# A change to a kernel

A Trainium2 kernel in Tile. Each change is traced through the code before it is run; then its result is given, and at the end why.

## The inputs

The reference program's inputs, by name, type and shape:

~~~text
L0_attn_x: float32 [8, 1024, 256]
L0_attn_w_qkv: float32 [768, 256]
L0_attn_w_proj: float32 [256, 256]
L0_attn_b_proj: float32 [256]
L0_ffn_gate_w: float32 [16, 256]
L0_ffn_gate_b: float32 [16]
L0_ffn_We1: float32 [16, 256, 128]
L0_ffn_be1: float32 [16, 128]
L0_ffn_We2: float32 [16, 128, 256]
L0_ffn_be2: float32 [16, 256]
L0_ffn_We3: float32 [16, 256, 128]
L0_ffn_be3: float32 [16, 128]
L0_ffn_ws1: float32 [256, 256]
L0_ffn_bs1: float32 [256]
L0_ffn_ws2: float32 [256, 256]
L0_ffn_bs2: float32 [256]
L0_ffn_ws3: float32 [256, 256]
L0_ffn_bs3: float32 [256]
~~~

## The kernel

This version passes the check below. Parts that the changes do not touch are left out, as marked.

~~~python
from contextlib import ExitStack
from functools import partial
import concourse.bass as bass
import concourse.tile as tile
from concourse import mybir
from concourse.ap import dram_disjoint_views
from concourse.masks import make_identity
from concourse._compat import with_exitstack
F32 = mybir.dt.float32
I32 = mybir.dt.int32
BF16 = mybir.dt.bfloat16
U32 = mybir.dt.uint32
AF = mybir.ActivationFunctionType
ALU = mybir.AluOpType
AX = mybir.AxisListType
PSUM = bass.MemoryType.PSUM
P = 128
BIG = 3.0e38
LN_EPS = 1e-5
ATTN_EPS = 1.1920928955078125e-07
@with_exitstack
def macaron_kernel(
# ... lines 23 to 34 left out
    ws2: bass.AP,
    ws3: bass.AP,
    bs2: bass.AP,
    bcol: bass.AP,
    out: bass.AP,
):
    nc = tc.nc
    B, N, D = x.shape
    E = wexp.shape[1]
    WROW = wexp.shape[2]
    HD = 16
    H = D // HD
    NT = N // P
    NC = D // P
    NS = ws1.shape[1] // P
    TB = 512
    TPB = TB // P
    NB = N // TB
    NG = 4
    EPG = E // NG
    T = B * N
    K = 2
    RB = 256
    NR = RB // P
    NBLK = (K * T) // RB + E - 1
    CAP = T + RB
    DR = D + 8
    SKIP = 1 << 24
    HT = TPB
    VL = 8
    N1 = ((T - N) * K - E * (RB - 1)) // RB // VL * VL
    NBH = -(-max(N1, NBLK - N1 + 1) // VL) * VL
    MB = T // RB
    USUAL = (K * T) // RB + E // 2 + 2
    GC = P // HT
    const = ctx.enter_context(tc.tile_pool(name="const", bufs=1))
    wp = ctx.enter_context(tc.tile_pool(name="weights", bufs=1))
    xpool = ctx.enter_context(tc.tile_pool(name="xres", bufs=4))
    big = ctx.enter_context(tc.tile_pool(name="big", bufs=3))
    mid = ctx.enter_context(tc.tile_pool(name="mid", bufs=3))
    rp = ctx.enter_context(tc.tile_pool(name="route", bufs=1))
    ps_h = ctx.enter_context(tc.tile_pool(name="ps_h", bufs=2, space=PSUM))
    ps_y = ctx.enter_context(tc.tile_pool(name="ps_y", bufs=2, space=PSUM))
    ps_m = ctx.enter_context(tc.tile_pool(name="ps_m", bufs=2, space=PSUM))
    x_v = x.rearrange("b (p j) d -> b p j d", p=P)
    out_v = out.rearrange("b (p j) d -> b p j d", p=P)
    xs_d = tc.dram_tile([E * CAP + RB, DR], F32, name="xs_d")
    xs_views = dram_disjoint_views(xs_d, B * NT * K + E + 2)
    ys_d = tc.dram_tile([K * T, D], F32, name="ys_d")
    ys_views = dram_disjoint_views(ys_d, NBLK * NR)
    ys_v = ys_d.rearrange("(k b p j) d -> k b p j d", k=K, b=B, p=P)
    xk_d = [tc.dram_tile([P, NT, D], F32, name=f"xk_{b}") for b in range(B)]
    xt_d = [tc.dram_tile([NB, P, NC, TB], F32, name=f"xt_{b}") for b in range(B)]
    def load_x(b, src, pieces=1):
        xt = xpool.tile([P, NT, D], F32, tag="x", name=f"x_{b}")
        n = NT // pieces
        for i in range(pieces):
            nc.sync.dma_start(
                out=xt[:, i * n : (i + 1) * n, :], in_=src[:, i * n : (i + 1) * n, :]
            )
        return xt
    xs = {0: load_x(0, x_v[0], 4)}
    ws1_sb = wp.tile([P, NC, NS * P], F32, name="ws1_sb")
    ws3_sb = wp.tile([P, NC, NS * P], F32, name="ws3_sb")
    ws2_sb = wp.tile([P, NS, D], F32, name="ws2_sb")
    nc.sync.dma_start(out=ws1_sb[:], in_=ws1.rearrange("(c p) i -> p c i", p=P))
    nc.sync.dma_start(out=ws3_sb[:], in_=ws3.rearrange("(c p) i -> p c i", p=P))
    gwT = wp.tile([P, NC, GC], F32, name="gwT")
    nc.vector.memset(gwT[:], 0.0)
    nc.sync.dma_start(out=gwT[:, :, 0:E], in_=gate_wT.rearrange("(c p) e -> p c e", p=P))
    bc = const.tile([P, 2 * NS], F32, name="bc")
# ... lines 106 to 108 left out
    gb = const.tile([P, E], F32, name="gb")
    nc.sync.dma_start(out=gb[:], in_=gate_b.partition_broadcast(P))
    hb2 = const.tile([P, D], F32, name="hb2")
    nc.sync.dma_start(out=hb2[:], in_=bs2.partition_broadcast(P))
    nc.vector.tensor_scalar(hb2[:], hb2[:], 0.5, None, ALU.mult)
    bpj = const.tile([P, D], F32, name="bpj")
    nc.sync.dma_start(out=bpj[:], in_=b_proj.partition_broadcast(P))
    wall = wp.tile([P, E, WROW], F32, name="wall")
    wqk_sb = wp.tile([P, NC, 2 * D], F32, name="wqk_sb")
    wv_sb = wp.tile([P, NC, D], F32, name="wv_sb")
    wproj_sb = wp.tile([P, NC, D], F32, name="wproj_sb")
    def load_late_weights():
        for g in range(4):
            es = slice(g * E // 4, (g + 1) * E // 4)
            nc.sync.dma_start(out=wall[:, es, :], in_=wexp[:, es, :])
        nc.sync.dma_start(out=wqk_sb[:], in_=w_qkT.rearrange("(c p) f -> p c f", p=P))
        nc.sync.dma_start(out=wv_sb[:], in_=w_v.rearrange("(c p) f -> p c f", p=P))
        nc.sync.dma_start(out=wproj_sb[:], in_=w_projT.rearrange("(c p) f -> p c f", p=P))
    ident = const.tile([P, P], F32, name="ident")
    make_identity(nc, ident[:])
    eps_ln = const.tile([P, 1], F32, name="eps_ln")
    nc.gpsimd.memset(eps_ln[:], LN_EPS)
    early = rp.tile([P, 1], F32, tag="rstd", name="early", bufs=2)
    nc.scalar.activation(early[:], eps_ln[:], AF.Sqrt)
    def ramp(n, first, step, name):
        t = const.tile([P, n], F32, name=name)
        nc.gpsimd.iota(
            t[:], pattern=[[step, n]], base=first, channel_multiplier=0,
            allow_small_or_imprecise_dtypes=True,
        )
        return t
    rev = ramp(E, E, -1, "rev")
    eoff = ramp(E, 0, CAP, "eoff")
    iblk = ramp(NBH, 0, 1, "iblk")
    gm1 = ramp(NG, -1, 1, "gm1")
    before = const.tile([P, NG, NG], F32, name="before")
# ... lines 145 to 149 left out
    headmask = const.tile([P, P // HD, HD], F32, name="headmask")
# ... lines 151 to 160 left out
    ones = const.tile([P, P], F32, name="ones")
    nc.gpsimd.memset(ones[:], 1.0)
    ones_c = const.tile([P, P], BF16, name="ones_c")
    nc.gpsimd.memset(ones_c[:], 1.0)
    nlow = const.tile([P, P], BF16, name="nlow")
# ... lines 166 to 168 left out
        base=0, channel_multiplier=1,
    )
    scanm = const.tile([P, E, NT], F32, name="scanm")
    nc.gpsimd.memset(scanm[:], 1.0)
    nc.gpsimd.memset(scanm[:, :, 0:1], 0.0)
    cwh = [const.tile([P, NT, K], F32, name=f"cwh_{b}") for b in range(B)]
    def half(tag, shape, name, dtype=F32):
        bufs = {"xn": 8, "xnT": 6, "k": 2}[tag]
        return big.tile(shape, dtype, tag=tag, name=name, bufs=bufs)
    def layernorm(xt, name, res, width, parts=1):
        n = NT // parts
        for part in range(parts):
            mv = rp.tile([P, n, 2], F32, tag="mv", name=f"mv_{name}_{part}", bufs=2)
            for t in range(n):
                st = rp.tile([P, 6], F32, tag="st", name=f"st_{name}_{part}_{t}", bufs=4)
# ... lines 184 to 187 left out
            rstd = rp.tile([P, n], F32, tag="rstd", name=f"rstd_{name}_{part}", bufs=2)
            nc.scalar.activation(rstd[:], mv[:, :, 1], AF.Sqrt, bias=eps_ln[:])
            nc.vector.reciprocal(rstd[:], rstd[:])
            nmr = rp.tile([P, n], F32, tag="nmr", name=f"nmr_{name}_{part}", bufs=2)
# ... lines 192 to 204 left out
    def transposed(xns, name, res):
        for nb, xn in enumerate(xns):
            xnT = half("xnT", [P, NC, TB], f"xnT_{name}_{nb}")
            for c in range(NC):
                pt = ps_m.tile([P, TPB, P], F32, tag="m", name=f"pt_{name}_{nb}_{c}")
                for t in range(TPB):
                    nc.tensor.transpose(
                        pt[:, t, :], xn[:, t, c * P : (c + 1) * P], ident[:]
                    )
                nc.scalar.copy(xnT[:, c, :], pt.rearrange("p t n -> p (t n)"))
            res.append(xnT)
            yield
    def tile_of(halves, c, j):
        return halves[j // HT][:, c, (j % HT) * P : (j % HT + 1) * P]
    def pick_first_max(vals, n, name, oh):
        mx = rp.tile([P, NT], F32, tag="mx", name=f"mx_{name}")
# ... lines 221 to 231 left out
    def new_base(which):
        base = rp.tile([P, E], F32, tag="base", name=f"base_{which}", bufs=2)
        nc.gpsimd.tensor_copy(base[:], eoff[:])
        return base
    def route(base, which, b, xns, xnT, fine=False):
        name = f"{which}_{b}"
        pgT = ps_m.tile([P, NB, P], F32, tag="m", name=f"pgT_{name}")
# ... lines 239 to 246 left out
        gT = mid.tile([P, NB, P], F32, tag="hb", name=f"gT_{name}", bufs=2)
        nc.scalar.copy(gT[:], pgT[:])
        yield
        pgs = ps_m.tile([P, NT, GC], F32, tag="m", name=f"pg_{name}")
# ... lines 251 to 256 left out
        sm = rp.tile([P, NT], F32, tag="sm", name=f"sm_{name}")
        pr = rp.tile([P, NT, E], F32, tag="pr", name=f"pr_{name}")
# ... lines 259 to 269 left out
        sc = rp.tile([P, NT, E], F32, tag="sc", name=f"sc_{name}")
# ... lines 271 to 275 left out
        hi = rp.tile([P, npair], F32, tag="hi", name=f"hi_{name}")
        lo = rp.tile([P, npair], F32, tag="lo", name=f"lo_{name}")
# ... lines 278 to 280 left out
        lv = lo.rearrange("p (g two) -> p g two", two=2)
        gs = rp.tile([P, NT, NG], F32, tag="gs", name=f"gs_{name}")
        g2 = rp.tile([P, NT * NG], F32, tag="g2", name=f"g2_{name}")
        l2 = rp.tile([P, NT * NG], F32, tag="l2", name=f"l2_{name}")
# ... lines 285 to 291 left out
        cg = rp.tile([P, NT, NG, NG], F32, tag="cum", name=f"cg_{name}")
# ... lines 293 to 299 left out
        won = rp.tile([P, NT, NG], F32, tag="won", name=f"won_{name}")
        lost = rp.tile([P, NT, NG], F32, tag="lost", name=f"lost_{name}")
# ... lines 302 to 314 left out
        oh = rp.tile([P, NT, K, E], F32, tag="oh", name=f"oh_{name}")
        rest = rp.tile([P, NT, E], F32, tag="sel", name=f"rest_{name}")
# ... lines 317 to 320 left out
        sel = rp.tile([P, E, NT], BF16, tag="sel", name=f"sel_{name}")
        cum = rp.tile([P, E, NT], BF16, tag="cum", name=f"cum_{name}")
# ... lines 323 to 331 left out
        pr_ = ps_m.tile([P, E * NT + E], F32, tag="m", name=f"prk_{name}")
# ... lines 333 to 344 left out
        tmp2 = rp.tile([P, NT, K, E], F32, tag="tmp", name=f"tmpw_{name}")
# ... lines 346 to 348 left out
        cw = rp.tile([P, NT, K], F32, tag="cw", name=f"cw_{name}", bufs=2)
        nc.vector.tensor_reduce(cw[:], tmp2[:], axis=AX.X, op=ALU.add)
        nc.gpsimd.tensor_scalar(cwh[b][:], cw[:], 0.5, None, ALU.mult)
        rk = rp.tile([P, E, NT], F32, tag="sc", name=f"rk_{name}")
# ... lines 353 to 357 left out
        tmp = rp.tile([P, NT, K, E], F32, tag="tmp", name=f"tmp_{name}")
# ... lines 359 to 363 left out
        row = rp.tile([P, NT, K], F32, tag="row", name=f"row_{name}")
        nc.vector.tensor_reduce(row[:], tmp[:], axis=AX.X, op=ALU.add)
        rowi = rp.tile([P, NT, K], I32, tag="rowi", name=f"rowi_{name}", bufs=2)
        nc.vector.tensor_copy(rowi[:], row[:])
        yield
        for k in range(K):
            for nb in range(NB):
                xn = xns[nb]
                nc.gpsimd.iota(
                    xn[:, :, D:DR], pattern=[[1, HT], [0, DR - D]],
                    base=k * T + b * N + nb * HT, channel_multiplier=NT,
                    allow_small_or_imprecise_dtypes=True,
                )
                for t in range(HT):
                    j = nb * HT + t
                    v = xs_views[(b * NT + j) * K + k]
                    nc.gpsimd.indirect_dma_start(
                        out=v[:, :],
                        out_offset=bass.IndirectOffsetOnAxis(
                            ap=rowi[:, j, k : k + 1], axis=0
                        ),
                        in_=xn[:, t, :], in_offset=None,
                    )
                    if fine:
                        yield
                if not fine:
                    yield
    def counts(base, name):
        cnt = rp.tile([1, E], F32, tag="cnt", name=f"cnt_{name}", bufs=2)
        nc.vector.tensor_tensor(cnt[:], base[0:1, :], eoff[0:1, :], ALU.subtract)
        nc.vector.tensor_scalar(cnt[:], cnt[:], 1.0 / RB, None, ALU.mult)
        return cnt
    def whole(cnt, name, op):
        more = half("xn", [1, E, MB], f"more_{name}")
        nc.vector.tensor_tensor(
            more[:], cnt[:].unsqueeze(2).to_broadcast([1, E, MB]),
            iblk[0:1, 0:MB].unsqueeze(1).to_broadcast([1, E, MB]), op,
        )
        nblk = rp.tile([1, E], F32, tag="nb", name=f"nb_{name}")
        nc.vector.tensor_reduce(nblk[:], more[:], axis=AX.X, op=ALU.add)
        return nblk
    def listed(nblk, off, name, res):
        end = rp.tile([1, E], F32, tag="end", name=f"end_{name}")
        nc.vector.tensor_tensor_scan(end[:], ones[0:1, 0:E], nblk[:], 0.0, ALU.mult, ALU.add)
        after = half("xn", [1, NBH, E], f"after_{name}", BF16)
        nc.vector.tensor_tensor(
            after[:], iblk[0:1, :].unsqueeze(2).to_broadcast([1, NBH, E]),
            end[:].unsqueeze(1).to_broadcast([1, NBH, E]), ALU.is_ge,
        )
        ev = rp.tile([1, NBH], F32, tag="ev", name=f"ev_{name}")
        rv = rp.tile([1, NBH], F32, tag="rv", name=f"rv_{name}")
        ok = rp.tile([1, NBH], F32, tag="ok", name=f"ok_{name}")
        nc.vector.tensor_reduce(ev[:], after[:], axis=AX.X, op=ALU.add)
        yield
        step = nblk
        if off is not None:
            step = rp.tile([1, E], F32, tag="step", name=f"step_{name}")
            nc.vector.tensor_tensor(step[:], nblk[:], off[:], ALU.add)
            nc.vector.tensor_tensor(
                step[:, 0 : E - 1], step[:, 0 : E - 1], off[:, 1:E], ALU.subtract
            )
        nc.vector.tensor_tensor(
            after[:], after[:], step[:].unsqueeze(1).to_broadcast([1, NBH, E]), ALU.mult
        )
        nc.vector.tensor_reduce(rv[:], after[:], axis=AX.X, op=ALU.add)
        yield
        nc.vector.tensor_scalar(ok[:], ev[:], float(E), float(RB), ALU.is_lt, ALU.mult)
        nc.vector.tensor_tensor(rv[:], iblk[0:1, :], rv[:], ALU.subtract)
        if off is not None:
            nc.vector.tensor_tensor(
                rv[:], rv[:], off[:, 0:1].to_broadcast([1, NBH]), ALU.add
            )
        nc.vector.tensor_tensor(rv[:], rv[:], ok[:], ALU.mult)
        nc.vector.scalar_tensor_tensor(rv[:], ev[:], float(CAP), rv[:], ALU.mult, ALU.add)
        if off is not None:
            nc.vector.tensor_copy(rv[:, NBLK - N1 : NBLK - N1 + 1], end[:, E - 1 : E])
        rmap = rp.tile([1, NBH], I32, tag="rmap", name=f"rmap_{name}", bufs=2)
        nc.vector.tensor_copy(rmap[:], rv[:])
        nc.vector.tensor_scalar(ev[:], ev[:], float(E - 1), None, ALU.min)
        emap = rp.tile([1, NBH], I32, tag="emap", name=f"emap_{name}", bufs=2)
        nc.vector.tensor_copy(emap[:], ev[:])
        res.append((emap, rmap))
        yield
    def first_map(base, which):
        name = f"{which}a"
        cnt = counts(base, name)
        nc.vector.tensor_scalar(cnt[:], cnt[:], -1.0, None, ALU.add)
        nblk = whole(cnt, name, ALU.is_ge)
        maps = []
        for _ in listed(nblk, None, name, maps):
            pass
        end = rp.tile([1, E], F32, tag="done", name=f"done_{name}", bufs=2)
        nc.vector.tensor_tensor_scan(end[:], ones[0:1, 0:E], nblk[:], 0.0, ALU.mult, ALU.add)
        nc.vector.tensor_tensor(end[:], end[:], nblk[:], ALU.subtract)
        nc.vector.tensor_scalar(end[:], end[:], -1.0, float(N1), ALU.mult, ALU.add)
        nc.vector.tensor_scalar(end[:], end[:], 0.0, None, ALU.max)
        nc.vector.tensor_tensor(end[:], end[:], nblk[:], ALU.min)
        fill = half("xn", [P, NR, DR], f"fill_{which}")
        nc.gpsimd.memset(fill[:], 0.0)
        nc.gpsimd.memset(fill[:, :, D : D + 1], float(SKIP))
        return maps, end, fill
    def second_map(base, which, maps, done):
        name = f"{which}b"
        last = rp.tile([1, E], I32, tag="last", name=f"last_{which}")
        nc.vector.tensor_copy(last[:], base[0:1, :])
        nblk = whole(counts(base, name), name, ALU.is_gt)
        nc.vector.tensor_tensor(nblk[:], nblk[:], done[:], ALU.subtract)
        yield last
        yield from listed(nblk, done, name, maps)
    def fill_up(last, fill):
        v = xs_views[B * NT * K + E]
        nc.sync.dma_start(
            out=v[E * CAP : E * CAP + RB, :].rearrange("(p s) d -> p s d", s=NR), in_=fill[:]
        )
        for e in range(E):
            if e % VL == 0:
                _, lv = nc.values_load_multi_w_load_instructions(
                    last[0:1, e : e + VL], engines=[mybir.EngineType.SP],
                    min_val=0, max_val=E * CAP - RB,
                    skip_runtime_bounds_check_because="counts of rows are at most all tokens",
                )
            v = xs_views[B * NT * K + e]
            nc.sync.dma_start(
                out=v[bass.ds(lv[e % VL], RB), :].rearrange("(p s) d -> p s d", s=NR),
                in_=fill[:],
            )
            if e % 2:
                yield
    def behind(routing, base, which, maps, done, fill):
        for _ in range(7):
            next(routing)
            yield
        other = second_map(base, which, maps, done)
        last = next(other)
        yield
        fills = fill_up(last, fill)
        live = True
        while live:
            live = False
            for g in (routing, routing, other, fills):
                if next(g, StopIteration) is not StopIteration:
                    live = True
                    yield
    def blocks(maps, which, steps, between):
        ENG = mybir.EngineType
        W2 = 2 * NC * P + 2
        evals, rvals = {}, {}
        xg, b2c, wc, at, xgT, hh = {}, {}, {}, {}, {}, {}
        def values(g):
            if g * VL >= NBLK:
                return
            emap, rmap = maps[g * VL >= N1]
            o = g * VL % N1
            _, rvals[g] = nc.values_load_multi_w_load_instructions(
                rmap[0:1, o : o + VL], engines=[ENG.SP],
                min_val=0, max_val=E * CAP,
                skip_runtime_bounds_check_because="the lists hold such values only",
            )
            _, evals[g] = nc.values_load_multi_w_load_instructions(
                emap[0:1, o : o + VL], engines=[ENG.SP, ENG.DVE, ENG.PE],
                min_val=0, max_val=E - 1,
                skip_runtime_bounds_check_because="the lists hold such values only",
            )
        def rows(i):
            xg[i] = mid.tile([P, NR, DR], F32, tag="u1", name=f"xg_{which}_{i}", bufs=4)
            src = xs_views[B * NT * K + E + 1] if 0 < i < N1 else xs_d
            nc.sync.dma_start(
                out=xg[i][:],
                in_=src[bass.ds(rvals[i // VL][i % VL], RB), :].rearrange(
                    "(p s) d -> p s d", s=NR
                ),
            )
        def bias(i):
            b2c[i] = mid.tile([P, D], F32, tag="b2c", name=f"b2c_{which}_{i}", bufs=4)
            nc.sync.dma_start(
                out=b2c[i][:],
                in_=be2[bass.ds(evals[i // VL][i % VL], 1), :].to_broadcast([P, D]),
            )
        def weights(i):
            wc[i] = big.tile([P, W2], F32, tag="wc", name=f"wc_{which}_{i}", bufs=3)
            nc.vector.tensor_copy(
                wc[i][:].unsqueeze(1), wall[:, bass.ds(evals[i // VL][i % VL], 1), 0:W2]
            )
        def transpose(i):
            pt = ps_m.tile([P, NC, RB], F32, tag="m", name=f"pxg_{which}_{i}")
            for s in range(NR):
                for c in range(NC):
                    nc.tensor.transpose(
                        pt[:, c, s * P : (s + 1) * P], xg[i][:, s, c * P : (c + 1) * P],
                        ident[:],
                    )
            xgT[i] = mid.tile([P, NC, RB], F32, tag="u2", name=f"xgT_{which}_{i}", bufs=3)
            nc.scalar.copy(xgT[i][:], pt[:])
            at[i] = mid.tile([P, NR, 1], I32, tag="at", name=f"at_{which}_{i}", bufs=6)
            nc.vector.tensor_copy(at[i][:], xg[i][:, :, D : D + 1])
            xg.pop(i)
        def first(i):
            p1 = ps_h.tile([P, RB], F32, tag="p1", name=f"q1_{which}_{i}")
            p3 = ps_h.tile([P, RB], F32, tag="p3", name=f"q3_{which}_{i}")
            w, t = wc.pop(i), xgT.pop(i)
            for pt_, o in ((p1, 0), (p3, NC * P)):
                for c in range(NC):
                    nc.tensor.matmul(
                        pt_[:], w[:, o + c * P : o + (c + 1) * P], t[:, c, :],
                        start=(c == 0), stop=(c == NC - 1),
                    )
            h = mid.tile([P, RB], F32, tag="hb", name=f"hb_{which}_{i}", bufs=2)
            nc.scalar.activation(h[:], p1[:], AF.Silu, bias=w[:, W2 - 2 : W2 - 1])
            nc.vector.scalar_tensor_tensor(
                h[:], p3[:], w[:, W2 - 1 : W2], h[:], ALU.add, ALU.mult
            )
            hh[i] = h
        def second(i):
            py = ps_y.tile([P, NR, D], F32, tag="y", name=f"qy_{which}_{i}")
            yo = mid.tile([P, NR, D], F32, tag="u3", name=f"yo_{which}_{i}", bufs=4)
            h, a, b2 = hh.pop(i), at.pop(i), b2c.pop(i)
            w2 = wall[:, bass.ds(evals[i // VL][i % VL], 1), W2 : W2 + D]
            for s in range(NR):
                nc.tensor.matmul(
                    py[:, s : s + 1, :], h[:, s * P : (s + 1) * P], w2, start=True, stop=True
                )
            nc.vector.tensor_tensor(
                yo[:], py[:], b2[:].unsqueeze(1).to_broadcast([P, NR, D]), ALU.add
            )
            for s in range(NR):
                nc.gpsimd.indirect_dma_start(
                    out=ys_views[i * NR + s][:, :],
                    out_offset=bass.IndirectOffsetOnAxis(ap=a[:, s, 0:1], axis=0),
                    in_=yo[:, s, :], in_offset=None,
                    bounds_check=K * T - 1, oob_is_err=False,
                )
        AHEAD = 4
        BIAS = 2
        def pipeline(lo, hi):
            if lo % VL:
                values(lo // VL)
            for i in range(lo, lo + AHEAD):
                if i % VL == 0:
                    values(i // VL)
                rows(i)
                if i < lo + BIAS:
                    bias(i)
            weights(lo)
            weights(lo + 1)
            transpose(lo)
            for i in range(lo, hi + 1):
                n = i + AHEAD
                if n < hi:
                    if n % VL == 0:
                        values(n // VL)
                    rows(n)
                if i + BIAS < hi:
                    bias(i + BIAS)
                if i + 2 < hi:
                    weights(i + 2)
                if i + 1 < hi:
                    transpose(i + 1)
                if i < hi:
                    first(i)
                if i > lo:
                    second(i - 1)
                if lo == 0:
                    next(steps, None)
                    for act in between.get(i, ()):
                        act()
        with tc.manual_schedule():
            pipeline(0, USUAL)
            _, (mv,) = nc.values_load_multi_w_load_instructions(
                maps[1][1][0:1, NBLK - N1 : NBLK - N1 + 1],
                engines=[ENG.SP, ENG.DVE, ENG.PE, ENG.Activation, ENG.Pool],
                min_val=0, max_val=NBLK - N1,
                skip_runtime_bounds_check_because="there are at most so many blocks",
            )
            with tc.If(mv > USUAL - N1):
                pipeline(USUAL, NBLK)
    def shared_units(xt, xnT, name):
        for nb in range(NB):
            nc.vector.tensor_tensor(
                xt[:, nb * HT : (nb + 1) * HT, :], xt[:, nb * HT : (nb + 1) * HT, :],
                hb2[:].unsqueeze(1).to_broadcast([P, HT, D]), ALU.add,
            )
            hs = []
            for s in range(NS):
                p1 = ps_h.tile([P, TB], F32, tag="p1", name=f"p1_{name}_{nb}_{s}")
                p3 = ps_h.tile([P, TB], F32, tag="p3", name=f"p3_{name}_{nb}_{s}")
                for pt, w in ((p1, ws1_sb), (p3, ws3_sb)):
                    for c in range(NC):
                        nc.tensor.matmul(
                            pt[:], w[:, c, s * P : (s + 1) * P], xnT[nb][:, c, :],
                            start=(c == 0), stop=(c == NC - 1),
                        )
                h = mid.tile([P, TB], F32, tag="u2", name=f"hs_{name}_{nb}_{s}", bufs=3)
                nc.scalar.activation(h[:], p1[:], AF.Silu, bias=bc[:, s : s + 1])
                nc.vector.scalar_tensor_tensor(
                    h[:], p3[:], bc[:, NS + s : NS + s + 1], h[:], ALU.add, ALU.mult
                )
                hs.append(h)
                yield
            for t0 in range(0, TPB, 2):
                py = ps_y.tile([P, 2, D], F32, tag="y", name=f"py_{name}_{nb}_{t0}")
                for t in (t0, t0 + 1):
                    for s in range(NS):
                        nc.tensor.matmul(
                            py[:, t - t0, :], hs[s][:, t * P : (t + 1) * P], ws2_sb[:, s, :],
                            start=(s == 0), stop=(s == NS - 1),
                        )
                j = nb * TPB + t0
                nc.vector.scalar_tensor_tensor(
                    xt[:, j : j + 2, :], py[:], 0.5, xt[:, j : j + 2, :], ALU.mult, ALU.add
                )
                yield
    def combine(which, b, xt):
        for j in range(0, NT, 2):
            for k in range(K):
                y = mid.tile([P, 2, D], F32, tag="u1", name=f"y_{which}_{b}_{j}_{k}", bufs=4)
                nc.sync.dma_start(out=y[:], in_=ys_v[k, b, :, j : j + 2, :])
                for t in range(2):
                    nc.vector.scalar_tensor_tensor(
                        xt[:, j + t, :], y[:, t, :], cwh[b][:, j + t, k : k + 1],
                        xt[:, j + t, :], ALU.mult, ALU.add,
                    )
            yield
    def attention(b, xt, axn, axnT):
        kh, qh = [], []
        ks = mid.tile([P, NB, D], F32, tag="u3", name=f"ks_{b}", bufs=4)
        pgs = [
            ps_h.tile([P, D], F32, tag="p3", name=f"pgs_{b}_{c}") for c in range(NC)
# ... lines 691 to 694 left out
        for j in range(NT):
# ... lines 696 to 699 left out
            pk = ps_h.tile([P, 2, D], F32, tag="p1", name=f"pk_{b}_{j}")
# ... lines 701 to 717 left out
        pks = ps_y.tile([P, D], F32, tag="y", name=f"pks_{b}")
# ... lines 719 to 722 left out
        ksb = mid.tile([P, D], F32, tag="b2c", name=f"ksb_{b}", bufs=4)
        nc.scalar.copy(ksb[:], pks[:])
        gs = big.tile([P, NC, D], F32, tag="wc", name=f"gsum_{b}", bufs=3)
# ... lines 726 to 729 left out
        for nb in range(NB):
            den = rp.tile([P, HT, H], F32, tag="den", name=f"den_{b}_{nb}", bufs=1)
# ... lines 732 to 745 left out
        cm = mid.tile([P, NC, P], F32, tag="hb", name=f"cm_{b}", bufs=2)
        for c2 in range(NC):
            pcx = ps_h.tile([P, P], F32, tag="p3", name=f"pcx_{b}_{c2}")
# ... lines 749 to 754 left out
        mm = big.tile([P, NC, D], F32, tag="wc", name=f"mm_{b}", bufs=3)
        for c2 in range(NC):
            pm = ps_y.tile([P, D], F32, tag="y", name=f"pm_{b}_{c2}")
# ... lines 758 to 761 left out
        for j in range(0, NT, 2):
            pp = ps_y.tile([P, 2, D], F32, tag="y", name=f"pp_{b}_{j}")
# ... lines 764 to 771 left out
    def part(gen, n):
        for _ in range(n):
            next(gen, None)
            yield
    def run(*gens):
        live = [g for g in gens if g is not None]
        while live:
            for g in list(live):
                if next(g, StopIteration) is StopIteration:
                    live.remove(g)
    xns, xnTs = {}, {}
    def normed(which, b):
        xns[b], xnTs[b] = [], []
        parts = NT // 2 if (which, b) == (0, 0) else 1
        yield from layernorm(xs[b], f"f{which}_{b}", xns[b], DR, parts)
        yield from transposed(xns[b], f"f{which}_{b}", xnTs[b])
    LATE = 3
    base = new_base(0)
    for r in range(B + 1):
# ... lines 791 to 794 left out
        s = r - 2
        routing = None
        if r >= 1:
            routing = route(base, 0, r - 1, xns.pop(r - 1), xnTs[r - 1], r == B)
        if r == B:
            maps, done, fill = first_map(base, 0)
            steps = behind(routing, base, 0, maps, done, fill)
        if r == B - 1:
            run(routing)
        run(
            normed(0, r) if r < B else None,
            routing if r < B else part(routing, 2),
            shared_units(xs[s], xnTs.pop(s), f"s0_{s}") if s >= 0 else None,
        )
        if 0 <= s < B - LATE:
            nc.sync.dma_start(out=xk_d[s][:], in_=xs.pop(s)[:])
    tc.no_sync_barrier()
    def park(b, j):
        nc.sync.dma_start(out=xk_d[b][:, j : j + 1, :], in_=xs[b][:, j : j + 1, :])
    def fetch(b, j):
        if j == 0:
            xs[b] = xpool.tile([P, NT, D], F32, tag="x", name=f"xf_{b}")
        nc.sync.dma_start(out=xs[b][:, j : j + 1, :], in_=xk_d[b][:, j : j + 1, :])
    def by_block(first, acts):
        return {first + i: [a] for i, a in enumerate(acts)}
    moves = [partial(fetch, 0, j) for j in range(NT)]
    for b in range(B - LATE, B - 1):
        moves += [partial(park, b, j) for j in range(NT)]
    moves += [partial(fetch, 1, j) for j in range(NT)]
    blocks(maps, 0, steps, by_block(N1, moves))
    for b in range(B - LATE, B - 1):
        xs.pop(b)
    s = B - 1
    late = shared_units(xs[s], xnTs.pop(s), f"s0_{s}")
    base = new_base(1)
    axns, last = {}, []
    def begin(b):
        yield from combine(0, b, xs[b])
        axns[b] = ([], [])
        yield from layernorm(xs[b], f"a{b}", axns[b][0], D)
        yield from transposed(axns[b][0], f"a{b}", axns[b][1])
    def finish(b):
        yield from normed(1, b)
        if b < B - LATE:
            nc.sync.dma_start(out=xk_d[b][:], in_=xs.pop(b)[:])
            for nb in range(NB):
                nc.sync.dma_start(out=xt_d[b][nb], in_=xnTs[b][nb][:])
        if b == B - 1:
            last.extend(first_map(base, 1))
        routing = route(base, 1, b, xns.pop(b), xnTs[b], b == B - 1)
        if b == B - 1:
            last.append(routing)
            routing = part(routing, 2)
        yield from routing
    for r in range(B + 2):
# ... lines 850 to 859 left out
        if r == 0:
            nc.sync.dma_start(out=xk_d[B - 1][:], in_=xs.pop(B - 1)[:])
        if r == B - 2:
            xs[B - 1] = load_x(B - 1, xk_d[B - 1])
# ... lines 864 to 866 left out
    def reload(b):
        xs[b] = load_x(b, xk_d[b])
        xnTs[b] = []
        for nb in range(NB):
            xnT = half("xnT", [P, NC, TB], f"xnTr_{b}_{nb}")
            nc.sync.dma_start(out=xnT[:], in_=xt_d[b][nb])
            xnTs[b].append(xnT)
    def reload_part(b, nb, c):
        if (nb, c) == (0, 0):
            xnTs[b] = []
        if c == 0:
            xnTs[b].append(half("xnT", [P, NC, TB], f"xnTr_{b}_{nb}"))
        nc.sync.dma_start(out=xnTs[b][nb][:, c, :], in_=xt_d[b][nb][:, c, :])
    moves = [partial(fetch, 0, j) for j in range(NT)]
    moves += [partial(reload_part, 0, nb, c) for nb in range(NB) for c in range(NC)]
    maps, done, fill, routing = last
    blocks(maps, 1, behind(routing, base, 1, maps, done, fill), by_block(N1, moves))
    late = list(range(B - LATE, B))
    for b in range(B - LATE):
        if b + 1 < B - LATE:
            reload(b + 1)
        run(
            shared_units(xs[b], xnTs.pop(b), f"s1_{b}"),
            combine(1, late[0], xs[late[0]]) if late else None,
            combine(1, b, xs[b]),
        )
        for o in (late.pop(0), b) if late else (b,):
            nc.sync.dma_start(out=out_v[o], in_=xs.pop(o)[:])
_SHAPE = (8, 1024, 256)
def kernel(**inputs):
    import numpy as _np
    import concourse.bacc as _bacc
    from concourse.bass_utils import run_bass_kernel_spmd as _run
    a = {k: _np.asarray(v) for k, v in inputs.items()}
    f = lambda n: a["L0_ffn_" + n]
    E, NS = f("be1").shape[0], f("bs1").shape[0] // P
    D = f("We1").shape[1]
# ... lines 904 to 910 left out
        axis=2,
# ... lines 912 to 932 left out
    for name, v in given.items():
        v = _np.ascontiguousarray(v)
        arrays[f"in_{name}_dram"] = v
        args.append(
            nc.dram_tensor(
# ... lines 938 to 940 left out
    args.append(nc.dram_tensor("out_0_dram", _SHAPE, F32, kind="ExternalOutput").ap())
# ... lines 942 to 946 left out
~~~

## The check

Each version is built for the chip and then run in the instruction-level simulator with its race detector on. The run must end, and the outputs must be finite and agree with the reference within bounds. A version can fail by a data race, a semaphore race, a deadlock, NaN or inf, wrong values, a read of memory that it has not written, or a refusal by the build. The simulator fills memory that was never written with NaN and refuses most reads of bytes that still belong to an earlier tile. Tile gives a tile its slot at its first write; tiles of one tag take their slots in the order in which the code first writes them, while other ready work may be reordered; a deadlock over slots is found when the kernel is built.

## Change 1, to the kernel above

~~~diff
--- before.py
+++ after.py
@@ -56,16 +56,17 @@
     K = 2
     RB = 256
     NR = RB // P
-    NBLK = (K * T) // RB + E - 1
-    CAP = T + RB
+    CAP = T + P
     DR = D + 8
     SKIP = 1 << 24
     HT = TPB
     VL = 8
     N1 = ((T - N) * K - E * (RB - 1)) // RB // VL * VL
-    NBH = -(-max(N1, NBLK - N1 + 1) // VL) * VL
-    MB = T // RB
-    USUAL = (K * T) // RB + E // 2 + 2
+    N2 = -(-((K * T - E) // P + E - NR * N1) // VL) * VL
+    NBLK = N1 + N2 // NR
+    NBH = -(-max(N1, N2 + 1) // VL) * VL
+    MB = T // P
+    USUAL = (K * T) // RB + E // NR // 2 + 1
     GC = P // HT
     const = ctx.enter_context(tc.tile_pool(name="const", bufs=1))
     wp = ctx.enter_context(tc.tile_pool(name="weights", bufs=1))
@@ -388,10 +389,10 @@
                         yield
                 if not fine:
                     yield
-    def counts(base, name):
+    def counts(base, name, unit):
         cnt = rp.tile([1, E], F32, tag="cnt", name=f"cnt_{name}", bufs=2)
         nc.vector.tensor_tensor(cnt[:], base[0:1, :], eoff[0:1, :], ALU.subtract)
-        nc.vector.tensor_scalar(cnt[:], cnt[:], 1.0 / RB, None, ALU.mult)
+        nc.vector.tensor_scalar(cnt[:], cnt[:], 1.0 / unit, None, ALU.mult)
         return cnt
     def whole(cnt, name, op):
         more = half("xn", [1, E, MB], f"more_{name}")
@@ -402,7 +403,7 @@
         nblk = rp.tile([1, E], F32, tag="nb", name=f"nb_{name}")
         nc.vector.tensor_reduce(nblk[:], more[:], axis=AX.X, op=ALU.add)
         return nblk
-    def listed(nblk, off, name, res):
+    def listed(nblk, off, name, res, unit):
         end = rp.tile([1, E], F32, tag="end", name=f"end_{name}")
         nc.vector.tensor_tensor_scan(end[:], ones[0:1, 0:E], nblk[:], 0.0, ALU.mult, ALU.add)
         after = half("xn", [1, NBH, E], f"after_{name}", BF16)
@@ -410,10 +411,9 @@
             after[:], iblk[0:1, :].unsqueeze(2).to_broadcast([1, NBH, E]),
             end[:].unsqueeze(1).to_broadcast([1, NBH, E]), ALU.is_ge,
         )
-        ev = rp.tile([1, NBH], F32, tag="ev", name=f"ev_{name}")
-        rv = rp.tile([1, NBH], F32, tag="rv", name=f"rv_{name}")
-        ok = rp.tile([1, NBH], F32, tag="ok", name=f"ok_{name}")
-        nc.vector.tensor_reduce(ev[:], after[:], axis=AX.X, op=ALU.add)
+        lists = half("xn", [1, 3, NBH], f"lists_{name}")
+        ev, rv, ok = (lists[:, i, :] for i in range(3))
+        nc.vector.tensor_reduce(ev, after[:], axis=AX.X, op=ALU.add)
         yield
         step = nblk
         if off is not None:
@@ -425,32 +425,32 @@
         nc.vector.tensor_tensor(
             after[:], after[:], step[:].unsqueeze(1).to_broadcast([1, NBH, E]), ALU.mult
         )
-        nc.vector.tensor_reduce(rv[:], after[:], axis=AX.X, op=ALU.add)
-        yield
-        nc.vector.tensor_scalar(ok[:], ev[:], float(E), float(RB), ALU.is_lt, ALU.mult)
-        nc.vector.tensor_tensor(rv[:], iblk[0:1, :], rv[:], ALU.subtract)
+        nc.vector.tensor_reduce(rv, after[:], axis=AX.X, op=ALU.add)
+        yield
+        nc.vector.tensor_scalar(ok, ev, float(E), float(unit), ALU.is_lt, ALU.mult)
+        nc.vector.tensor_tensor(rv, iblk[0:1, :], rv, ALU.subtract)
         if off is not None:
             nc.vector.tensor_tensor(
-                rv[:], rv[:], off[:, 0:1].to_broadcast([1, NBH]), ALU.add
-            )
-        nc.vector.tensor_tensor(rv[:], rv[:], ok[:], ALU.mult)
-        nc.vector.scalar_tensor_tensor(rv[:], ev[:], float(CAP), rv[:], ALU.mult, ALU.add)
+                rv, rv, off[:, 0:1].to_broadcast([1, NBH]), ALU.add
+            )
+        nc.vector.tensor_tensor(rv, rv, ok, ALU.mult)
+        nc.vector.scalar_tensor_tensor(rv, ev, float(CAP), rv, ALU.mult, ALU.add)
         if off is not None:
-            nc.vector.tensor_copy(rv[:, NBLK - N1 : NBLK - N1 + 1], end[:, E - 1 : E])
+            nc.vector.tensor_copy(rv[:, N2 : N2 + 1], end[:, E - 1 : E])
         rmap = rp.tile([1, NBH], I32, tag="rmap", name=f"rmap_{name}", bufs=2)
-        nc.vector.tensor_copy(rmap[:], rv[:])
-        nc.vector.tensor_scalar(ev[:], ev[:], float(E - 1), None, ALU.min)
+        nc.vector.tensor_copy(rmap[:], rv)
+        nc.vector.tensor_scalar(ev, ev, float(E - 1), None, ALU.min)
         emap = rp.tile([1, NBH], I32, tag="emap", name=f"emap_{name}", bufs=2)
-        nc.vector.tensor_copy(emap[:], ev[:])
+        nc.vector.tensor_copy(emap[:], ev)
         res.append((emap, rmap))
         yield
     def first_map(base, which):
         name = f"{which}a"
-        cnt = counts(base, name)
+        cnt = counts(base, name, RB)
         nc.vector.tensor_scalar(cnt[:], cnt[:], -1.0, None, ALU.add)
         nblk = whole(cnt, name, ALU.is_ge)
         maps = []
-        for _ in listed(nblk, None, name, maps):
+        for _ in listed(nblk, None, name, maps, RB):
             pass
         end = rp.tile([1, E], F32, tag="done", name=f"done_{name}", bufs=2)
         nc.vector.tensor_tensor_scan(end[:], ones[0:1, 0:E], nblk[:], 0.0, ALU.mult, ALU.add)
@@ -458,35 +458,31 @@
         nc.vector.tensor_scalar(end[:], end[:], -1.0, float(N1), ALU.mult, ALU.add)
         nc.vector.tensor_scalar(end[:], end[:], 0.0, None, ALU.max)
         nc.vector.tensor_tensor(end[:], end[:], nblk[:], ALU.min)
-        fill = half("xn", [P, NR, DR], f"fill_{which}")
+        nc.vector.tensor_scalar(end[:], end[:], float(NR), None, ALU.mult)
+        fill = half("xn", [P, DR], f"fill_{which}")
         nc.gpsimd.memset(fill[:], 0.0)
-        nc.gpsimd.memset(fill[:, :, D : D + 1], float(SKIP))
+        nc.gpsimd.memset(fill[:, D : D + 1], float(SKIP))
         return maps, end, fill
     def second_map(base, which, maps, done):
         name = f"{which}b"
         last = rp.tile([1, E], I32, tag="last", name=f"last_{which}")
         nc.vector.tensor_copy(last[:], base[0:1, :])
-        nblk = whole(counts(base, name), name, ALU.is_gt)
+        nblk = whole(counts(base, name, P), name, ALU.is_gt)
         nc.vector.tensor_tensor(nblk[:], nblk[:], done[:], ALU.subtract)
         yield last
-        yield from listed(nblk, done, name, maps)
+        yield from listed(nblk, done, name, maps, P)
     def fill_up(last, fill):
         v = xs_views[B * NT * K + E]
-        nc.sync.dma_start(
-            out=v[E * CAP : E * CAP + RB, :].rearrange("(p s) d -> p s d", s=NR), in_=fill[:]
-        )
+        nc.sync.dma_start(out=v[E * CAP : E * CAP + P, :], in_=fill[:])
         for e in range(E):
             if e % VL == 0:
                 _, lv = nc.values_load_multi_w_load_instructions(
                     last[0:1, e : e + VL], engines=[mybir.EngineType.SP],
-                    min_val=0, max_val=E * CAP - RB,
+                    min_val=0, max_val=E * CAP - P,
                     skip_runtime_bounds_check_because="counts of rows are at most all tokens",
                 )
             v = xs_views[B * NT * K + e]
-            nc.sync.dma_start(
-                out=v[bass.ds(lv[e % VL], RB), :].rearrange("(p s) d -> p s d", s=NR),
-                in_=fill[:],
-            )
+            nc.sync.dma_start(out=v[bass.ds(lv[e % VL], P), :], in_=fill[:])
             if e % 2:
                 yield
     def behind(routing, base, which, maps, done, fill):
@@ -509,41 +505,57 @@
         W2 = 2 * NC * P + 2
         evals, rvals = {}, {}
         xg, b2c, wc, at, xgT, hh = {}, {}, {}, {}, {}, {}
-        def values(g):
-            if g * VL >= NBLK:
-                return
-            emap, rmap = maps[g * VL >= N1]
-            o = g * VL % N1
-            _, rvals[g] = nc.values_load_multi_w_load_instructions(
+        def values(i):
+            n, lst = (NR, 1) if i >= N1 else (1, 0)
+            emap, rmap = maps[lst]
+            o = (i - lst * N1) * n // VL * VL
+            _, rl = nc.values_load_multi_w_load_instructions(
                 rmap[0:1, o : o + VL], engines=[ENG.SP],
                 min_val=0, max_val=E * CAP,
                 skip_runtime_bounds_check_because="the lists hold such values only",
             )
-            _, evals[g] = nc.values_load_multi_w_load_instructions(
+            _, el = nc.values_load_multi_w_load_instructions(
                 emap[0:1, o : o + VL], engines=[ENG.SP, ENG.DVE, ENG.PE],
                 min_val=0, max_val=E - 1,
                 skip_runtime_bounds_check_because="the lists hold such values only",
             )
+            b0 = lst * N1 + o // n
+            for k in range(VL // n):
+                rvals[b0 + k] = rl[k * n : (k + 1) * n]
+                evals[b0 + k] = el[k * n : (k + 1) * n]
+        def begins(i):
+            return i % VL == 0 if i < N1 else (i - N1) % (VL // NR) == 0
         def rows(i):
             xg[i] = mid.tile([P, NR, DR], F32, tag="u1", name=f"xg_{which}_{i}", bufs=4)
-            src = xs_views[B * NT * K + E + 1] if 0 < i < N1 else xs_d
-            nc.sync.dma_start(
-                out=xg[i][:],
-                in_=src[bass.ds(rvals[i // VL][i % VL], RB), :].rearrange(
-                    "(p s) d -> p s d", s=NR
-                ),
-            )
+            if i < N1:
+                src = xs_views[B * NT * K + E + 1] if i else xs_d
+                nc.sync.dma_start(
+                    out=xg[i][:],
+                    in_=src[bass.ds(rvals[i][0], RB), :].rearrange("(p s) d -> p s d", s=NR),
+                )
+                return
+            for s in range(NR):
+                nc.sync.dma_start(
+                    out=xg[i][:, s, :], in_=xs_d[bass.ds(rvals[i][s], P), :]
+                )
         def bias(i):
-            b2c[i] = mid.tile([P, D], F32, tag="b2c", name=f"b2c_{which}_{i}", bufs=4)
-            nc.sync.dma_start(
-                out=b2c[i][:],
-                in_=be2[bass.ds(evals[i // VL][i % VL], 1), :].to_broadcast([P, D]),
-            )
+            if i < N1:
+                b2c[i] = mid.tile([P, 1, D], F32, tag="b2c", name=f"b2c_{which}_{i}", bufs=4)
+            else:
+                b2c[i] = half("xn", [P, NR, D], f"b2c_{which}_{i}")
+            for s, e in enumerate(evals[i]):
+                nc.sync.dma_start(
+                    out=b2c[i][:, s, :], in_=be2[bass.ds(e, 1), :].to_broadcast([P, D])
+                )
         def weights(i):
-            wc[i] = big.tile([P, W2], F32, tag="wc", name=f"wc_{which}_{i}", bufs=3)
-            nc.vector.tensor_copy(
-                wc[i][:].unsqueeze(1), wall[:, bass.ds(evals[i // VL][i % VL], 1), 0:W2]
-            )
+            if i < N1:
+                wc[i] = big.tile([P, 1, W2], F32, tag="wc", name=f"wc_{which}_{i}", bufs=3)
+            else:
+                wc[i] = half("xn", [P, NR, W2], f"wc_{which}_{i}")
+            for s, e in enumerate(evals[i]):
+                nc.vector.tensor_copy(
+                    wc[i][:, s : s + 1, :], wall[:, bass.ds(e, 1), 0:W2]
+                )
         def transpose(i):
             pt = ps_m.tile([P, NC, RB], F32, tag="m", name=f"pxg_{which}_{i}")
             for s in range(NR):
@@ -561,29 +573,34 @@
             p1 = ps_h.tile([P, RB], F32, tag="p1", name=f"q1_{which}_{i}")
             p3 = ps_h.tile([P, RB], F32, tag="p3", name=f"q3_{which}_{i}")
             w, t = wc.pop(i), xgT.pop(i)
+            n = RB // len(evals[i])
+            parts = [(s, slice(s * n, (s + 1) * n)) for s in range(RB // n)]
             for pt_, o in ((p1, 0), (p3, NC * P)):
-                for c in range(NC):
-                    nc.tensor.matmul(
-                        pt_[:], w[:, o + c * P : o + (c + 1) * P], t[:, c, :],
-                        start=(c == 0), stop=(c == NC - 1),
-                    )
+                for s, cs in parts:
+                    for c in range(NC):
+                        nc.tensor.matmul(
+                            pt_[:, cs], w[:, s, o + c * P : o + (c + 1) * P], t[:, c, cs],
+                            start=(c == 0), stop=(c == NC - 1),
+                        )
             h = mid.tile([P, RB], F32, tag="hb", name=f"hb_{which}_{i}", bufs=2)
-            nc.scalar.activation(h[:], p1[:], AF.Silu, bias=w[:, W2 - 2 : W2 - 1])
-            nc.vector.scalar_tensor_tensor(
-                h[:], p3[:], w[:, W2 - 1 : W2], h[:], ALU.add, ALU.mult
-            )
+            for s, cs in parts:
+                nc.scalar.activation(h[:, cs], p1[:, cs], AF.Silu, bias=w[:, s, W2 - 2 : W2 - 1])
+                nc.vector.scalar_tensor_tensor(
+                    h[:, cs], p3[:, cs], w[:, s, W2 - 1 : W2], h[:, cs], ALU.add, ALU.mult
+                )
             hh[i] = h
         def second(i):
             py = ps_y.tile([P, NR, D], F32, tag="y", name=f"qy_{which}_{i}")
             yo = mid.tile([P, NR, D], F32, tag="u3", name=f"yo_{which}_{i}", bufs=4)
             h, a, b2 = hh.pop(i), at.pop(i), b2c.pop(i)
-            w2 = wall[:, bass.ds(evals[i // VL][i % VL], 1), W2 : W2 + D]
+            w2s = [wall[:, bass.ds(e, 1), W2 : W2 + D] for e in evals[i]]
             for s in range(NR):
                 nc.tensor.matmul(
-                    py[:, s : s + 1, :], h[:, s * P : (s + 1) * P], w2, start=True, stop=True
+                    py[:, s : s + 1, :], h[:, s * P : (s + 1) * P], w2s[s % len(w2s)],
+                    start=True, stop=True,
                 )
             nc.vector.tensor_tensor(
-                yo[:], py[:], b2[:].unsqueeze(1).to_broadcast([P, NR, D]), ALU.add
+                yo[:], py[:], b2[:].to_broadcast([P, NR, D]) if i < N1 else b2[:], ALU.add
             )
             for s in range(NR):
                 nc.gpsimd.indirect_dma_start(
@@ -595,11 +612,11 @@
         AHEAD = 4
         BIAS = 2
         def pipeline(lo, hi):
-            if lo % VL:
-                values(lo // VL)
-            for i in range(lo, lo + AHEAD):
-                if i % VL == 0:
-                    values(i // VL)
+            if not begins(lo):
+                values(lo)
+            for i in range(lo, min(lo + AHEAD, hi)):
+                if begins(i):
+                    values(i)
                 rows(i)
                 if i < lo + BIAS:
                     bias(i)
@@ -609,8 +626,8 @@
             for i in range(lo, hi + 1):
                 n = i + AHEAD
                 if n < hi:
-                    if n % VL == 0:
-                        values(n // VL)
+                    if begins(n):
+                        values(n)
                     rows(n)
                 if i + BIAS < hi:
                     bias(i + BIAS)
@@ -629,12 +646,12 @@
         with tc.manual_schedule():
             pipeline(0, USUAL)
             _, (mv,) = nc.values_load_multi_w_load_instructions(
-                maps[1][1][0:1, NBLK - N1 : NBLK - N1 + 1],
+                maps[1][1][0:1, N2 : N2 + 1],
                 engines=[ENG.SP, ENG.DVE, ENG.PE, ENG.Activation, ENG.Pool],
-                min_val=0, max_val=NBLK - N1,
-                skip_runtime_bounds_check_because="there are at most so many blocks",
-            )
-            with tc.If(mv > USUAL - N1):
+                min_val=0, max_val=N2,
+                skip_runtime_bounds_check_because="there are at most so many half blocks",
+            )
+            with tc.If(mv > (USUAL - N1) * NR):
                 pipeline(USUAL, NBLK)
     def shared_units(xt, xnT, name):
         for nb in range(NB):
@@ -815,13 +832,16 @@
         if j == 0:
             xs[b] = xpool.tile([P, NT, D], F32, tag="x", name=f"xf_{b}")
         nc.sync.dma_start(out=xs[b][:, j : j + 1, :], in_=xk_d[b][:, j : j + 1, :])
-    def by_block(first, acts):
-        return {first + i: [a] for i, a in enumerate(acts)}
+    def by_block(acts):
+        res = {}
+        for i, a in enumerate(acts):
+            res.setdefault(N1 + i * (USUAL - N1) // len(acts), []).append(a)
+        return res
     moves = [partial(fetch, 0, j) for j in range(NT)]
     for b in range(B - LATE, B - 1):
         moves += [partial(park, b, j) for j in range(NT)]
     moves += [partial(fetch, 1, j) for j in range(NT)]
-    blocks(maps, 0, steps, by_block(N1, moves))
+    blocks(maps, 0, steps, by_block(moves))
     for b in range(B - LATE, B - 1):
         xs.pop(b)
     s = B - 1
@@ -880,7 +900,7 @@
     moves = [partial(fetch, 0, j) for j in range(NT)]
     moves += [partial(reload_part, 0, nb, c) for nb in range(NB) for c in range(NC)]
     maps, done, fill, routing = last
-    blocks(maps, 1, behind(routing, base, 1, maps, done, fill), by_block(N1, moves))
+    blocks(maps, 1, behind(routing, base, 1, maps, done, fill), by_block(moves))
     late = list(range(B - LATE, B))
     for b in range(B - LATE):
         if b + 1 < B - LATE:
~~~

### Trace

**Step 1. Hunks in order.**
- Constants: CAP, N2, NBLK, NBH, MB, USUAL. They size `xs_d`, `ys_views`, `iblk`, `rmap` and `emap`.
- `counts` takes a unit.
- `listed`: three `rp` tiles become one `xn` tile `lists`; rows scale by `unit`; the total goes to index N2.
- `first_map`: `done` is scaled by NR; `fill` is [P, DR]. `second_map` counts in P. `fill_up` writes P rows.
- `values`/`begins`: one block of list 2 takes two entries.
- `rows`, `bias`, `weights`: two DMAs or copies for i >= N1, with `wc` and `b2c` moved to tag `xn`.
- `first`, `second`: column halves with their own weights.
- `pipeline`: `min`, `begins`. The `If` threshold counts half blocks.
- `by_block` spreads the moves.

**Step 2. Numbers.** B=8, N=1024, D=256, T=8192. `lo.rearrange("p (g two)...")` beside `l2` of NT*NG gives two pairs per group, so EPG=4 and E=16. N1 = (14336-4080)//256 = 40, already a multiple of 8. Old: NBLK=79, USUAL=74. New: N2 = 127+16-80 = 63, rounded up to 64; NBLK=72; NBH = 65 rounded up to 72; MB=64; USUAL=64+4+1=69; CAP=8320.

**Step 3. Is N2 enough?** The sum of ceil(c/128) is at most (16384+16*127)//128 = 143. The first list takes 40 whole blocks, and at least 40 exist because (14336-4080)/256 > 40, so `done` sums to 80 halves. The remainder is at most 63, under 64. One expert holds at most 8192 rows, or 64 halves, which equals MB. `iblk[0:1, 0:MB]` has 72 entries to read from.

**Step 4. List arithmetic.** For expert e, `rv` becomes j - sum(nblk) - off_0 + off_e + off_0, times 128, plus e*CAP. `off` is already in halves through `float(NR)`. `after` is BF16, and the products are integers of magnitude at most 144, below 256, so exact. Entries past the end get E*CAP = 133120, exact in fp32. Index 64 receives `end[:, E-1]` before the copy to `rmap`, and no block reads entry 64 (the last load is o=56..63).

**Step 5. Could a gathered row be unwritten or outside?** The fill begins at `last` and covers 128 rows. A count of 8192 ends at 8320 = CAP, inside the expert's own region. A partial half needs at most 127 padding rows. The skip region E*CAP..E*CAP+127 is filled, and list 2 reads just P rows there. List 1 would read 256 rows at E*CAP only for an invalid entry, and step 3 leaves none. `xs_d` has E*CAP+256 rows, so the static bound holds too. Column D of the fill holds SKIP, beyond `bounds_check`.

**Step 6. Ordering in DRAM.** Blocks 1..39 read through view E+1, which orders nothing against batch 7 scatters or the fills. Their rows are whole 256-row blocks from the first seven batches; later scatters and fills begin at or after the older counts. For i >= 40 `xs_d[...]` is the parent tensor, so both DMAs depend on every earlier view write. The yields in `listed` (3) and `fill_up` (8) are unchanged, as is N1, so the steps sit where they did relative to `values(40)` at i=36.

**Step 7. Value groups.** i=0: n=1, o=0, b0=0, eight lists of one. n=40 (at i=36): `begins` gives 0%4, o=0, b0=40, four pairs for 40..43. n=68: o=56, b0=68, filling 68..71. In the `If`, lo=69: `begins` is false (29%4=1), so `values(69)` gives o=58//8*8=56, b0=68 and loads 68..71 again. `min(73, 72)` stops `rows` at 71; `bias` and `weights` take 69 and 70, then 71 comes in the loop; `second(71)` runs at i=72. Every key exists before use.

**Step 8. The threshold.** Blocks 40..68 cover 58 halves. `mv > 29*2` runs the rest exactly when 59 or more exist. `max_val` 64 contains 63.

**Step 9. Does tag `xn` overflow its 8 slots?** Slot size is HT*DR*4 = 4224 B; the new `wc` takes 2*514*4 = 4112, `b2c` 2048, `more` 4096, `after` 2304, `lists` 864. No growth. Live tiles at steady i: b2c i-1..i+2 (4) and wc i..i+2 (3), so 7. The pair for block 40 arrives at i=38, after the routing and fill steps that must precede `values(40)`, so `xns`, `fill` and `lists` have all had their last access issued. Around `second_map`: 2 xns + fill + more + after + lists = 6. `first_map` at r=B: the same kinds, at most 6. Each holder's last reader is earlier in the order than a ninth first write, so no cycle forms.

**Step 10. PSUM groups.** `p1` takes columns 0:128 for c=0,1 and then 128:256 for c=0,1. The second `start=True` clears bits over the bank. The Trainium skill's PSUM page says it clears bits and not data, and that only a group still open is hurt; the s=0 group is finished. The activation of half 1 reads `p1` while VectorE reads `p3` for half 0: these are separate tiles, hence separate banks.

**Step 11. Layout and operands.** Old blocks use row 2p+s; new ones use row p of part s. The transposes, `cs`, `w[:, s, ...]`, `h[:, s*P...]`, `a[:, s, 0:1]` and `b2[:, s]` all share s. For i < N1, `w2s[s % 1]` is the single weight and [P,1,D] broadcasts. `ev`, `rv` and `ok` are [1,72] slices of one tile, each written before being read.

**Step 12. Registers.** On PE, when group n loads, blocks n-5 to n-1 are pending: 10 old values plus 8 new make 18, where 8-block groups gave 13. On SP 4+8+8 = 20 against 18. The Trainium skill does not state a register count; the growth is modest and no printed line shows a limit.

**Step 13. Moves.** Phase 0 has 32 moves at 40 + i*29//32, the last at 68, inside the loop to 69. Order is kept, so `fetch(1, 0)` (index 24) follows the end of park 5 (index 15), and the four `xres` slots suffice. Phase 1 has 12, the last at 66.

**Step 14. SBUF.** Three 288-byte-class tiles leave `rp`; `rmap`, `emap` and `iblk` grow by about a hundred bytes per copy. The net change is small.

**Step 15. Weighing.** No fault was followed to failure. The riskiest new access is the paired use of `xn` slots by `wc` and `b2c`, closed by `second(i - 1)` and `first(i)` freeing them at 7 of 8. Residual risks are register pressure and hidden lines. The forecast is that the version passes.

Verdict before the run: it passes the check (chance of passing: 77 in 100).

### Result

The version passed the check. It also gave the right result on a Trainium2 chip.

## Why change 1 passed

A near version read memory that it had not written, or went out of bounds:

~~~text
RuntimeError: Attempt to read data for sbuf tensor xf_1_5460 (id: 882) accessed memory that's potentially conflicting with
  - x_5_1026 (line 90, id: 194)
~~~

From that version to this one:

~~~diff
--- before.py
+++ after.py
@@ -833,11 +833,14 @@
             xs[b] = xpool.tile([P, NT, D], F32, tag="x", name=f"xf_{b}")
         nc.sync.dma_start(out=xs[b][:, j : j + 1, :], in_=xk_d[b][:, j : j + 1, :])
-    def by_block(first, acts):
-        return {first + i: [a] for i, a in enumerate(acts)}
+    def by_block(acts):
+        res = {}
+        for i, a in enumerate(acts):
+            res.setdefault(N1 + i * (USUAL - N1) // len(acts), []).append(a)
+        return res
     moves = [partial(fetch, 0, j) for j in range(NT)]
     for b in range(B - LATE, B - 1):
         moves += [partial(park, b, j) for j in range(NT)]
     moves += [partial(fetch, 1, j) for j in range(NT)]
-    blocks(maps, 0, steps, by_block(N1, moves))
+    blocks(maps, 0, steps, by_block(moves))
     for b in range(B - LATE, B - 1):
         xs.pop(b)
@@ -898,5 +901,5 @@
     moves += [partial(reload_part, 0, nb, c) for nb in range(NB) for c in range(NC)]
     maps, done, fill, routing = last
-    blocks(maps, 1, behind(routing, base, 1, maps, done, fill), by_block(N1, moves))
+    blocks(maps, 1, behind(routing, base, 1, maps, done, fill), by_block(moves))
     late = list(range(B - LATE, B))
     for b in range(B - LATE):
~~~

The place most easily broken is the schedule of moves inside `pipeline(0, USUAL)`. The change lowers `USUAL` from 74 to 69, and `between` is consulted only under `if lo == 0`, in `for i in range(lo, hi + 1)`, so a key above 69 is silently skipped.

Phase 0 has 32 moves: 8 `fetch(0, j)`, 16 `park` and 8 `fetch(1, j)`. The near version keyed them `first + i`, giving 40 to 71. Keys 70 and 71, which are `fetch(1, 6)` and `fetch(1, 7)`, never ran. Two of the eight column groups of `xf_1` therefore stayed unwritten, in a slot that likely still held `x_5`. The message names exactly those tiles: a read of `xf_1_5460` conflicting with `x_5_1026`. Which instruction reads first is not printed; likely it is `combine` on batch 1.

`N1 + i * (USUAL - N1) // len(acts)` closes this: for i = 31 it gives 40 + 899 // 32 = 68. It stays nondecreasing, and `setdefault(...).append(a)` keeps both moves where keys coincide, so parks still precede the fetches of batch 1. In the kernel before the change, `USUAL` = 74 protected the old form, since 71 was in range.

That `between` drops such keys comes from the code; that stale bytes may not be read comes from the message.

The trace in hindsight. The forecast was right. Step 13 decided it: it recounted the 32 moves, placed the last at 68 "inside the loop to 69", and checked that `fetch(1, 0)` follows the parking of batch 5. The final step, however, named the `xn` slots as the riskiest access, not these moves.

Step 14 is false in "Three 288-byte-class tiles leave `rp`": the tiles removed were [1, 40] in F32, 160 bytes each; 288 bytes is the new row length of 72 entries.

Step 9 rested partly on left-out lines of `route` for when the routing ends. Step 2 inferred E = 16, and step 12 left the register limit open. The pass shows that slots and registers sufficed for this build.

To carry over. When a change shortens a loop that also runs side actions looked up by block number, recount the last key against the new bound, because in this kernel `between.get(i, ())` drops a key past the end without any error.
